# A change to a kernel

A Trainium2 kernel in raw Bass. Each change is traced through the code before it is run; then its result is given, and at the end why.

## The inputs

From the reference program:

~~~python
kernel_name = 'mk_hybrid_d1_jaxref_r4_7b71c8'
~~~

The reference program's inputs, by name, type and shape:

~~~text
L0_attn_a_x: float32 [8, 512, 256]
L0_attn_a_qkv_w: float32 [768, 256]
L0_attn_a_qkv_b: float32 [768]
L0_attn_a_out_w: float32 [256, 256]
L0_attn_a_out_b: float32 [256]
L0_attn_b_Wq: float32 [256, 256]
L0_attn_b_Wk: float32 [256, 256]
L0_attn_b_Wv: float32 [256, 256]
L0_attn_b_Wo: float32 [256, 256]
L0_ffn_Wq: float32 [256, 256]
L0_ffn_routers: float32 [255, 256]
L0_ffn_leaf_keys: float32 [256, 256]
L0_ffn_leaf_values: float32 [256, 256]
L0_ffn_Wout_w: float32 [256, 256]
L0_ffn_Wout_b: float32 [256]
~~~

## The kernel

This version passes the check below. Parts that the changes do not touch are left out, as marked.

~~~python
from contextlib import ExitStack
import numpy as np
import concourse.bass as bass
from concourse import mybir
F32 = mybir.dt.float32
BF16 = mybir.dt.bfloat16
ALU = mybir.AluOpType
ACT = mybir.ActivationFunctionType
AX_X = mybir.AxisListType.X
P = 128
BATCH, T, D = 8, 512, 256
HEADS = 16
DH = D // HEADS
PAIRS = DH // 2
TILES = T // P
KC = D // P
LEVELS = 8
LEAVES = 2 ** LEVELS
NODES = LEAVES - 1
EPS = 1e-5
THETA = 10000.0
SCALE = float(DH) ** -0.5
MASKED = -1e30
DMA = 16
GROUP = 4
GROUPS = HEADS // GROUP
COLS = 32
VALUE = DH + 1
QUERY_PARTS = (0, 0, 0, 1, 1, 2)
KEY_PARTS = (0, 1, 2, 0, 1, 0)
SPLITS = len(QUERY_PARTS)
SPLIT_ROWS = SPLITS * DH
SHIFT_ROW = SPLIT_ROWS
STACK_ROWS = SPLIT_ROWS + 1
STEPS = GROUPS * TILES
SLOTS = STEPS * GROUP
GROUP_SLOTS = SLOTS // GROUPS
LEAD = 24
SHIFT_LAG = 2
MIX_LAG = 8
OUT_LAG = MIX_LAG + 1
TURN_LAG = MIX_LAG + 4
RING = 4
SCORE_BANKS = 3
PHASES = 2 * BATCH
AHEAD = 3
FINISH = (
    ("bias_input", 0, (), 1), ("bias_input", 1, (), 3),
    ("turn_attended", 0, (18,), 19), ("turn_attended", 1, (19,), 20),
    ("project_out", 0, (21, 22), 23), ("project_out", 1, (23, 24), 25),
    ("moments", 0, (), 24), ("moments", 1, (), 26), ("spread", 0, (), 27),
    ("normalize", 0, (), 29), ("normalize", 1, (), 30),
    ("turn_normed", 0, (31,), 32), ("turn_normed", 1, (32,), 33),
    ("gates", 0, (34, 35), 36), ("gates", 1, (36, 37), 38),
    ("leaves", 0, (), 40), ("leaves", 1, (), 42), ("leaves", 2, (), 44), ("leaves", 3, (), 46), ("leaves", 4, (), 48),
    ("turn_leaves", 0, (50,), 51), ("turn_leaves", 1, (51,), 52),
    ("mix", 0, (53, 54), 55), ("mix", 1, (55, 56), 57),
)
PREPARE_PLAIN = (
    ("moments", 0, (), 0), ("moments", 1, (), 1), ("spread", 0, (), 2), ("normalize", 0, (), 4), ("normalize", 1, (), 5),
    ("turn_normed", 0, (6,), 7), ("turn_normed", 1, (7,), 8),
    ("heads_k", 0, (9, 10), 11), ("heads_k", 1, (11, 12), 13),
    ("heads_q", 0, (13, 14), 15), ("heads_q", 1, (15, 16), 17),
    ("high_k", 0, (), 11), ("rest_k", 0, (), 12), ("middle_k", 0, (), 13), ("low_k", 0, (), 14),
    ("high_k", 1, (), 13), ("rest_k", 1, (), 14), ("middle_k", 1, (), 15), ("low_k", 1, (), 16),
    ("high_q", 0, (), 15), ("rest_q", 0, (), 16), ("middle_q", 0, (), 17), ("low_q", 0, (), 18),
    ("high_q", 1, (), 17), ("rest_q", 1, (), 18), ("middle_q", 1, (), 19), ("low_q", 1, (), 20),
    ("values", 0, (SLOTS + 2, SLOTS + 3), SLOTS + 4), ("values", 1, (SLOTS + 4, SLOTS + 5), SLOTS + 6),
)
PREPARE_CAUSAL = (
    ("moments", 0, (), 0), ("moments", 1, (), 1), ("spread", 0, (), 2), ("normalize", 0, (), 4), ("normalize", 1, (), 5),
    ("turn_normed", 0, (6,), 7), ("turn_normed", 1, (7,), 8),
    ("heads_k", 0, (9, 10), 11), ("heads_k", 1, (11, 12), 13),
    ("products_k", 0, (), 12), ("products_k", 1, (), 12), ("products_k", 2, (), 14), ("products_k", 3, (), 14),
    ("heads_q", 0, (13, 14), 15), ("heads_q", 1, (15, 16), 17),
    ("rotate_k", 0, (), 17), ("rotate_k", 1, (), 17), ("high_k", 0, (), 18), ("high_k", 1, (), 18),
    ("products_q", 0, (), 18), ("products_q", 1, (), 18), ("products_q", 2, (), 19), ("products_q", 3, (), 19),
    ("rest_k", 0, (), 19), ("rest_k", 1, (), 20), ("middle_k", 0, (), 20), ("middle_k", 1, (), 21),
    ("low_k", 0, (), 21), ("low_k", 1, (), 22),
    ("rotate_q", 0, (), 24), ("rotate_q", 1, (), 24), ("high_q", 0, (), 25), ("high_q", 1, (), 25),
    ("rest_q", 0, (), 26), ("rest_q", 1, (), 27), ("middle_q", 0, (), 27), ("middle_q", 1, (), 28),
    ("low_q", 0, (), 28), ("low_q", 1, (), 29),
    ("values", 0, (SLOTS + 2, SLOTS + 3), SLOTS + 4), ("values", 1, (SLOTS + 4, SLOTS + 5), SLOTS + 6),
)
PREPARE_FIRST = (
    ("moments", 0), ("spread", 0), ("normalize", 0), ("moments", 1), ("spread", 1), ("normalize", 1),
# ... lines 87 to 91 left out
FINISH_LAST = (
# ... lines 93 to 99 left out
LEAF_LEVELS = ((0, 1, 2, 3), (4, 5), (6,), (7,), (7,))
BANK_STEPS = ("turn_attended", "project_out", "turn_normed", "gates", "turn_leaves", "mix", "heads_k", "heads_q",
              "values")
PLAIN_DMAS, CAUSAL_DMAS = 2 * SPLITS, 4 * SPLITS
EVENTS = (
    "scores_full", "max_done", "shift_full", "shift_row", "shift_sent0", "shift_sent1", "keyed_full",
    "exp_done", "causal_done", "mixed_done", "out_ready", "out_turned", "inverse_done", "attended",
    "moments_done", "spread_done", "variance", "rstd", "normed", "turned_full", "turned", "added_full",
    "x_ready", "biased", "gates_full", "gates", "level_done", "heads_full", "raw_ready", "product_done",
# ... lines 109 to 111 left out
def causal(n):
    return n >= PHASES - AHEAD or (n >= AHEAD and n % 2 == AHEAD % 2)
def element(n):
    if n >= PHASES - AHEAD:
        return n - PHASES + BATCH
    return n if n < AHEAD else (n - AHEAD) // 2 + (0 if causal(n) else AHEAD)
def alone(n):
    return n < 0 or n >= PHASES
def tiles(i, n):
    return range(2 * i, 2 * i + 2) if alone(n) else range(TILES)
def work_of(n):
    if n > 0:
        yield from ((m_slots, slot, step, i, n - 1) for step, i, m_slots, slot in FINISH)
    for m in (n, n + 1):
        if 0 < m < PHASES:
            for step, i, m_slots, slot in PREPARE_CAUSAL if causal(m) else PREPARE_PLAIN:
                if slot // SLOTS == n + 1 - m:
                    yield tuple(s % SLOTS for s in m_slots), slot % SLOTS, step, i, m
def schedule(n):
    due = {}
    for _, slot, step, i, m in sorted(work_of(n), key=lambda w: w[1]):
        due.setdefault(slot, []).append((step, i, m))
    return due
def matmul_schedule(n):
    due = {}
    for slots, _, step, i, m in sorted(work_of(n), key=lambda w: w[1]):
        for part, slot in enumerate(slots):
            due.setdefault(slot, []).append((step, i, m, part))
    return due
def score_unit(n, slot):
    n, unit = n + (slot + LEAD) // SLOTS, (slot + LEAD) % SLOTS
    return n, unit, unit // 16, unit % 16 // TILES, unit % TILES
def score_bank(n, unit):
    return (unit + n % 2) % SCORE_BANKS
def units_since(n, unit):
    before = [(p, u) for p in (n - 1, n) for u in range(SLOTS) if (p, u) < (n, unit)]
    return next(i for i, (p, u) in enumerate(reversed(before)) if score_bank(p, u) == score_bank(n, unit))
def shift_due(n, unit):
    return unit % 16 == SHIFT_LAG and 16 < n * SLOTS + unit < PHASES * SLOTS + 16
def out_due(n, slot):
    if slot % GROUP_SLOTS == (GROUP_SLOTS - GROUP + TURN_LAG) % GROUP_SLOTS and (n > 0 or slot >= TURN_LAG):
        return (slot // GROUP_SLOTS - (1 if TURN_LAG >= GROUP else 0)) % GROUPS
    return None
def work_banks():
    uses = [(step, i, 0, -1) for step, i in PREPARE_FIRST if step in BANK_STEPS]
    for n in range(PHASES + 1):
        for slot in range(-LEAD if n == 0 else 0, SLOTS if n < PHASES else 0):
            if shift_due(*score_unit(n, slot)[:2]):
                uses.append(("turn_max", n, slot))
            if slot >= 0:
                if out_due(n, slot) is not None:
                    uses.append(("turn_out", n, slot))
# ... lines 164 to 168 left out
    def __init__(self):
        self.n = dict.fromkeys(EVENTS, 0)
        self.last_read = {}
    def add(self, event, times=1):
        self.n[event] += times
    def some(self, event, back=0):
        return self.n[event] > back
    def of(self, event, back=0):
        return self.n[event] - back
    def next(self, event):
        self.add(event)
        return self.of(event)
def build(nc, x, w, out):
    with ExitStack() as ctx:
        def sb(name, shape, dt=F32):
            return ctx.enter_context(nc.sbuf_tensor(name, shape, dt))
        def bank(name, shape):
            return ctx.enter_context(nc.psum_tensor(name, shape, F32))
        def sem(name):
            return ctx.enter_context(nc.semaphore(name))
# ... lines 189 to 193 left out
        cosine = sb("cosine", [P, T])
        sine = sb("sine", [P, T])
        ident = sb("ident", [P, P])
        ident_b = sb("ident_b", [P, P], BF16)
        mask_b = sb("mask_b", [P, T], BF16)
        minus_half = sb("minus_half", [P, TILES])
        x_in = sb("x_in", [P, TILES, D])
# ... lines 201 to 205 left out
        q_stack = [sb(f"q_stack{s}", [P, HEADS, T], BF16) for s in range(2)]
        k_stack = [sb(f"k_stack{s}", [P, HEADS, T], BF16) for s in range(2)]
        v_flat = [sb(f"v_ones{s}", [P, TILES * HEADS * VALUE + COLS - VALUE]) for s in range(2)]
        def values_of(s):
            return v_flat[s][:, 0:TILES * HEADS * VALUE].rearrange("p (t h d) -> p t h d", t=TILES, h=HEADS)
# ... lines 211 to 214 left out
        scratch = sb("scratch", [P, 5, 1024])
        probs = [sb(f"probs{i}", [P, GROUP, T]) for i in range(RING)]
        out_raw = [sb(f"out_raw{i}", [P, T]) for i in range(2)]
        neg_max = [sb(f"neg_max{i}", [P, TILES, GROUP], BF16) for i in range(2)]
        shift_both = sb("shift_rows", [COLS + GROUP, T], BF16)
        shift_rows = [shift_both[COLS * i:COLS * i + GROUP, :] for i in range(2)]
        inverse = sb("inverse", [P, TILES, GROUP])
        moments = sb("moments", [P, TILES, 6])
        spread = sb("spread", [P, TILES, 2])
        variance = sb("variance", [P, TILES])
        rstd = sb("rstd", [P, TILES])
        def tiles_of(i):
            return scratch[:, i, :].rearrange("p (t n) -> p t n", t=TILES)
        def halves_of(i):
            return scratch[:, i, :].rearrange("p (c n) -> p c n", c=2)
        def staged(i, n):
            room = (x_kept, x_causal)[i // 2][:, 2 * (i % 2):2 * (i % 2) + 2, :].rearrange("p t n -> p (t n)")
            return room[:, 0:KC * n].rearrange("p (k n) -> p k n", k=KC)
# ... lines 233 to 236 left out
        def rest_of(which, m):
            return halves_of(1) if which == "q" and not causal(m) else halves_of(4)
        ps_max = [bank(f"ps_max{i}", [P, T]) for i in range(SCORE_BANKS)]
# ... lines 240 to 242 left out
        bank_of = {use: ps_work[i] for use, i in work_banks().items()}
        def by_tile(bank):
            return bank[:, :].rearrange("p (t n) -> p t n", t=2)
        def by_head(bank):
            return bank[:, :].rearrange("p (q j c) -> p q j c", q=TILES, j=GROUP)
        def as_rows(bank):
            return bank[0:GROUP, 0:T // 2].bitcast(BF16)
        on = {name: sem(name) for name in EVENTS}
        first_loaded = sem("first_loaded")
        fold_loaded = sem("fold_loaded")
        rest_loaded = sem("rest_loaded")
        zeroed = sem("zeroed")
        constants = sem("constants")
        rounded = sem("rounded")
        ones_made = sem("ones_made")
        ones_set = sem("ones_set")
        fold_full = sem("fold_full")
        leaf_sum = sem("leaf_sum")
        folded = sem("folded")
        FIRST = ("a_k", "a_q", "a_v", "a_k_bias", "a_q_bias", "a_v_bias")
        FOLD = ("ffn_q", "routers", "leaf_values", "ffn_o", "ffn_bias")
        REST = ("a_o", "b_q", "b_k", "b_v", "b_o", "a_o_bias", "cosine", "sine")
# ... lines 265 to 281 left out
        def program(core, steps, opening, closing):
            def phase(n):
                due = schedule(n)
                for slot in range(SLOTS):
                    core(n, slot)
                    for step, i, m in due.get(slot, ()):
                        if step in steps:
                            steps[step](m, i, n, bank_of.get((step, i, m, n)))
            for step, i in PREPARE_FIRST:
                if step in steps:
                    steps[step](0, i, -1, bank_of.get((step, i, 0, -1)))
            opening()
            for n in range(PHASES):
                phase(n)
            closing()
            for step, i in FINISH_LAST:
                if step in steps:
                    steps[step](PHASES - 1, i, PHASES, bank_of.get((step, i, PHASES - 1, PHASES)))
# ... lines 300 to 303 left out
        def kept(m):
            return x_kept if m < PHASES - 2 else x_moved if m < PHASES - 1 else x_plain
        @block.sync
        def _(sp):
            count = Count()
            def one(tensor, e):
                return tensor[e].rearrange("(t p) d -> p t d", p=P)
# ... lines 311 to 317 left out
                    sp.wait_ge(on["x_ready"], count.of("x_ready"))
                    sp.nop(nofuse=True)
                sp.dma_start(x_again[:, :, :], one(x, element(m))).then_inc(on["x_again"], DMA)
            def core(n, slot):
                if slot == 0:
                    if n > 0:
                        count.add("keyed_full", SLOTS)
                    else:
                        load_x(1)
                if slot == 10 and n + 2 < PHASES and not causal(n + 2):
                    load_x(n + 2)
                if slot == 40 and not causal(n):
                    load_again(n)
# ... lines 331 to 340 left out
            def stack_high(which):
                def step(m, i, n, bank):
                    count.add("high")
                    if i == 0:
                        return
                    if count.some("keyed_full"):
                        sp.wait_ge(on["keyed_full"], count.of("keyed_full"))
                        sp.nop(nofuse=True)
                    sp.wait_ge(on["high"], count.of("high"))
                    sp.nop(nofuse=True)
                    stack(m, which, 0)
                return step
            def stack_middle(which):
                def step(m, i, n, bank):
                    count.add("middle")
                    if i == 1:
                        sp.wait_ge(on["middle"], count.of("middle"))
                        sp.nop(nofuse=True)
                        stack(m, which, 1)
                return step
            def stack_low(which):
                def step(m, i, n, bank):
                    count.add("low")
                    if i == 1:
                        sp.wait_ge(on["low"], count.of("low"))
                        sp.nop(nofuse=True)
                        stack(m, which, 2)
                return step
            def normalize(m, i, n, bank):
                count.add("normed")
# ... lines 371 to 403 left out
                                 x_causal[:, some[0]:some[-1] + 1, :]).then_inc(on["stored"], DMA)
                    count.add("stored")
            def opening():
                pass
            sp.sem_inc(on["stored"], DMA)
            count.add("stored")
            load_x(0)
# ... lines 411 to 416 left out
            program(core, dict(high_k=stack_high("k"), middle_k=stack_middle("k"),
                                          low_k=stack_low("k"), high_q=stack_high("q"),
                                          middle_q=stack_middle("q"), low_q=stack_low("q"),
                                          normalize=normalize, project_out=project_out, mix=mix),
                    opening, opening)
            sp.wait_ge(on["stored"], count.of("stored") * DMA)
        @block.gpsimd
        def _(pool):
            count = Count()
            for t in (ident, mask_b):
                pool.memset(t[:, :], 0.0).then_inc(zeroed, 1)
            pool.memset(minus_half[:, :], -0.5).then_inc(zeroed, 1)
            for s in range(2):
                pool.memset(v_flat[s][:, TILES * HEADS * VALUE:], 0.0).then_inc(zeroed, 1)
                pool.memset(values_of(s)[:, :, :, DH:VALUE], 1.0).then_inc(constants, 1)
            pool.wait_ge(zeroed, 5)
            pool.affine_select(out=ident[:, :], in_=ident[:, :], compare_op=ALU.not_equal, fill=1.0, base=0,
# ... lines 434 to 438 left out
            pool.wait_ge(ones_made, 1)
            for s in range(2):
                pool.dma_start(k_stack[s][SHIFT_ROW:STACK_ROWS, :, :], ones).then_inc(ones_set, DMA)
            def send_shift(n, slot):
                n, unit, g, _, _ = score_unit(n, slot)
                if not shift_due(n, unit):
                    return
                n, g = (n, g - 1) if g else (n - 1, GROUPS - 1)
                pool.wait_ge(on["shift_row"], count.next("shift_row"))
                pool.nop(nofuse=True)
                sent = on["shift_sent0"] if g % 2 == 0 else on["shift_sent1"]
                pool.dma_start(q_stack[n % 2][SHIFT_ROW:STACK_ROWS, GROUP * g:GROUP * (g + 1), :],
                               shift_rows[g % 2]).then_inc(sent, DMA)
            def core(n, slot):
                send_shift(n, slot)
                step, r = slot // 4, slot % 4
                if r == 3:
                    count.add("exp_done", GROUP)
                    if causal(n):
                        kb = step % TILES
                        tile = probs[step % RING][:, :, P * kb:P * kb + P]
                        pool.wait_ge(on["exp_done"], count.of("exp_done"))
                        pool.nop(nofuse=True)
                        pool.affine_select(out=tile, in_=tile, compare_op=ALU.is_ge, fill=0.0, base=0,
                                           pattern=[[0, GROUP], [1, P]], channel_multiplier=-1)\
                            .then_inc(on["causal_done"], 1)
# ... lines 465 to 480 left out
            def normalize(m, i, n, bank):
                count.add("normed")
# ... lines 483 to 497 left out
            def heads(m, i, n, bank):
                if not causal(m):
                    count.add("raw_ready")
            def rotate(m, i, n, bank):
                if causal(m):
                    count.add("rotated")
# ... lines 504 to 511 left out
                return step
            def opening():
                pool.wait_ge(rest_loaded, DMA * len(REST))
                for slot in range(-LEAD, 0):
                    send_shift(0, slot)
            def closing():
                pass
            program(core, dict(bias_input=bias_input, spread=spread_step, normalize=normalize,
# ... lines 520 to 523 left out
        @block.scalar
        def _(act):
            count = Count()
            act.wait_ge(constants, 4)
            act.activation(ident_b[:, :], ident[:, :], ACT.Copy).then_inc(rounded, 1)
            act.wait_ge(first_loaded, DMA * len(FIRST))
            def core(n, slot):
                step, j = slot // GROUP, slot % GROUP
                kb = step % TILES
                q0 = P * kb if causal(n) else 0
                if j == 0:
                    if count.some("mixed_done", RING - 1):
                        act.wait_ge(on["mixed_done"], count.of("mixed_done", RING - 1))
                    count.add("mixed_done")
                act.wait_ge(on["keyed_full"], count.next("keyed_full"))
                act.activation(probs[step % RING][:, j, q0:T], ps_key[slot % 2][:, 0:T - q0], ACT.Exp,
                               scale=SCALE).then_inc(on["exp_done"], 1)
                ended = (GROUP_SLOTS - GROUP + OUT_LAG) % GROUP_SLOTS
                if slot % GROUP_SLOTS == ended and (n > 0 or slot >= GROUP_SLOTS):
                    copy_out((slot // GROUP_SLOTS - 1) % GROUPS, OUT_LAG // GROUP)
            def copy_out(g, begun):
                act.wait_ge(on["mixed_done"], count.of("mixed_done", begun))
                act.activation(out_raw[g % 2][:, :], ps_out[:, :], ACT.Copy).then_inc(on["out_ready"], 1)
            def opening():
                pass
            def closing():
                copy_out(GROUPS - 1, 0)
# ... lines 551 to 596 left out
        def _(dve):
            count = Count()
            def largest(n, slot):
                at = n, slot
                n, unit, g, j, qt = score_unit(n, slot)
                if n < PHASES:
                    keys = P * (qt + 1) if causal(n) else T
                    dve.wait_ge(on["scores_full"], count.next("scores_full"))
                    src, dst = ps_max[score_bank(n, unit)][:, 0:keys], neg_max[g % 2][:, qt, j:j + 1]
                    if causal(n):
                        dve.tensor_tensor_reduce(out=src, in0=src, in1=mask_b[:, T - keys:], scale=-1.0,
                                                 scalar=-MASKED, op0=ALU.add, op1=ALU.min, accum_out=dst)\
                           .then_inc(on["max_done"], 1)
                    else:
                        dve.tensor_reduce(out=dst, in_=src, axis=AX_X, op=ALU.max, negate=True)\
                           .then_inc(on["max_done"], 1)
                if shift_due(n, unit):
                    h, bank = (g + 1) % 2, bank_of["turn_max", *at]
                    sent = on["shift_sent0"] if h == 0 else on["shift_sent1"]
                    dve.wait_ge(on["shift_full"], count.next("shift_full"))
                    if count.some(f"shift_sent{h}"):
                        dve.wait_ge(sent, count.of(f"shift_sent{h}") * DMA)
                    count.add(f"shift_sent{h}")
                    dve.tensor_copy(shift_rows[h], as_rows(bank)).then_inc(on["shift_row"], 1)
            def divide(g, bank):
                turned = by_head(bank)
                if count.some("attended"):
                    dve.wait_ge(on["attended"], count.of("attended"))
                count.add("attended")
                dve.wait_ge(on["out_turned"], count.next("out_turned"))
                dve.reciprocal(inverse[:, :, :], turned[:, :, :, DH]).then_inc(on["inverse_done"], 1)
                dve.wait_ge(on["inverse_done"], count.next("inverse_done"))
                dst = attended[:, :, GROUP * DH * g:GROUP * DH * (g + 1)].rearrange("p q (j d) -> p q j d", j=GROUP)
                dve.tensor_tensor(dst, turned[:, :, :, 0:DH],
                                  inverse[:, :, :].unsqueeze(3).broadcast_to([P, TILES, GROUP, DH]), ALU.mult)\
                   .then_inc(on["attended"], 1)
            def core(n, slot):
                largest(n, slot)
                if out_due(n, slot) is not None:
                    divide(out_due(n, slot), bank_of["turn_out", n, slot])
            def opening():
                dve.wait_ge(fold_loaded, DMA * len(FOLD))
                dve.wait_ge(fold_full, 1)
                for c in range(KC):
                    dve.tensor_copy(gate_w[:, c, 0:NODES], ps_max[c][:, 0:NODES]).then_inc(folded, 1)
                    dve.tensor_tensor(leaf_w[:, c, :], ps_key[c][:, 0:D], attended[:, 0, :], ALU.add)\
                       .then_inc(leaf_sum, 1)
                dve.wait_ge(leaf_sum, KC)
                dve.tensor_scalar(leaf_w[:, :, :], leaf_w[:, :, :], 2.0 ** -LEVELS, None, ALU.mult).then_inc(folded, 1)
                for slot in range(-LEAD, 0):
                    largest(0, slot)
            def closing():
                divide(GROUPS - 1, bank_of["turn_out", PHASES, 0])
            def add(m, i, bank, src):
                two = slice(2 * i, 2 * i + 2)
                dst = x_causal if causal(m) else x_plain
                dve.wait_ge(on["added_full"], count.next("added_full"))
                dve.tensor_tensor(dst[:, two, :], by_tile(bank), src[:, two, :], ALU.add).then_inc(on["x_ready"], 1)
                count.add("x_ready")
# ... lines 656 to 757 left out
            def low_step(m, i, n, bank):
                count.add("low")
# ... lines 760 to 776 left out
        def _(pe):
            count = Count()
            def take(bank, event):
                if bank.name in count.last_read:
                    read, n = count.last_read[bank.name]
                    pe.wait_ge(on[read], count.of(read, count.n[read] - n))
                count.add(event)
                count.last_read[bank.name] = event, count.n[event]
            pe.wait_ge(constants, 4)
            pe.wait_ge(rounded, 1)
            pe.wait_ge(first_loaded, DMA * len(FIRST))
            def scores(n, unit, g, j, qt):
                if unit == 0:
                    held = on["stacked0"] if n % 2 == 0 else on["stacked1"]
                    count.add(f"stacked{n % 2}", CAUSAL_DMAS if causal(n) else PLAIN_DMAS)
                    pe.wait_ge(held, count.of(f"stacked{n % 2}") * DMA)
                h = GROUP * g + j
                keys = P * (qt + 1) if causal(n) else T
                back = units_since(n, unit)
                if count.some("max_done", back):
                    pe.wait_ge(on["max_done"], count.of("max_done", back))
                count.add("max_done")
                dst = ps_max[score_bank(n, unit)]
                pe.matmul(dst[:, 0:keys], q_stack[n % 2][0:SPLIT_ROWS, h, P * qt:P * qt + P],
                          k_stack[n % 2][0:SPLIT_ROWS, h, 0:keys], start=True, stop=True).then_inc(on["scores_full"], 1)
            def turn_max(g, begun, bank):
                pe.wait_ge(on["max_done"], count.of("max_done", begun))
                take(bank, "shift_row")
                for qt in range(TILES):
                    last = pe.transpose(as_rows(bank)[:, P * qt:P * qt + P], neg_max[g % 2][:, qt, :], ident_b[:, :])
                last.then_inc(on["shift_full"], 1)
            def ahead(n, slot):
                at = n, slot
                n, unit, g, j, qt = score_unit(n, slot)
                if n < PHASES:
                    scores(n, unit, g, j, qt)
                if shift_due(n, unit):
                    turn_max((g - 1) % GROUPS, SHIFT_LAG + 1 if n < PHASES else 0, bank_of["turn_max", *at])
            def by_key(n, slot):
                step, j = slot // GROUP, slot % GROUP
                g, kb = step // TILES, step % TILES
                q0 = P * kb if causal(n) else 0
                if kb == 0 and j == 0:
                    sent = on["shift_sent0"] if g % 2 == 0 else on["shift_sent1"]
                    pe.wait_ge(sent, count.next(f"shift_sent{g % 2}") * DMA)
                if count.some("exp_done", 1):
                    pe.wait_ge(on["exp_done"], count.of("exp_done", 1))
                count.add("exp_done")
                h = GROUP * g + j
                pe.matmul(ps_key[slot % 2][:, 0:T - q0], k_stack[n % 2][0:STACK_ROWS, h, P * kb:P * kb + P],
                          q_stack[n % 2][0:STACK_ROWS, h, q0:T], start=True, stop=True).then_inc(on["keyed_full"], 1)
            def mixed(n, step, begun):
                g, kb = step // TILES, step % TILES
                q0 = P * kb if causal(n) else 0
                if causal(n):
                    pe.wait_ge(on["causal_done"], count.next("causal_done"))
                else:
                    pe.wait_ge(on["exp_done"], count.of("exp_done", begun))
                if step == 0:
                    pe.wait_ge(on["values_ready"], count.of("values_ready"))
                if kb == 0:
                    if count.some("out_ready"):
                        pe.wait_ge(on["out_ready"], count.of("out_ready"))
                    count.add("out_ready")
                for j in range(GROUP):
                    at = VALUE * (HEADS * kb + GROUP * g + j)
                    last = pe.matmul(ps_out[COLS * j:COLS * j + COLS, q0:T], v_flat[n % 2][:, at:at + COLS],
                                     probs[step % RING][:, j, q0:T], start=(kb == 0), stop=(kb == TILES - 1),
                                     tile_position=(0, COLS * j))
                last.then_inc(on["mixed_done"], 1)
            def turn_out(g, bank):
                pe.wait_ge(on["out_ready"], count.of("out_ready"))
                take(bank, "attended")
                for qt in range(TILES):
                    last = pe.transpose(bank[:, P * qt:P * qt + P], out_raw[g % 2][:, P * qt:P * qt + P], ident[:, :])
                last.then_inc(on["out_turned"], 1)
            def core(n, slot):
                ahead(n, slot)
                if out_due(n, slot) is not None:
                    turn_out(out_due(n, slot), bank_of["turn_out", n, slot])
                by_key(n, slot)
                if slot % GROUP == MIX_LAG % GROUP:
                    step = (slot - MIX_LAG) // GROUP
                    if step >= 0:
                        mixed(n, step, MIX_LAG - GROUP + 1)
                    elif n > 0:
                        mixed(n - 1, step + STEPS, MIX_LAG - GROUP + 1)
            def opening():
                pe.wait_ge(fold_loaded, DMA * len(FOLD))
                for c in range(KC):
                    for k in range(KC):
                        pe.matmul(ps_max[c][:, 0:NODES], staged(0, D)[:, k, P * c:P * c + P], staged(1, NODES)[:, k, :],
                                  start=(k == 0), stop=(k == KC - 1))
                for c in range(KC):
                    for k in range(KC):
                        last = pe.matmul(ps_key[c][:, 0:D], staged(2, D)[:, k, P * c:P * c + P], staged(3, D)[:, k, :],
                                         start=(k == 0), stop=(k == KC - 1))
                last.then_inc(fold_full, 1)
                pe.wait_ge(folded, KC + 1)
                pe.wait_ge(ones_set, 2 * DMA)
                for slot in range(-LEAD, 0):
                    ahead(0, slot)
            def closing():
                for late in range(MIX_LAG // GROUP):
                    step = STEPS - MIX_LAG // GROUP + late
                    mixed(PHASES - 1, step, SLOTS - GROUP * (step + 1))
                turn_out(GROUPS - 1, bank_of["turn_out", PHASES, 0])
            def turn_tiles(src, i, bank):
                take(bank, "turned")
                for k in range(KC):
                    for t in range(2):
                        last = pe.transpose(by_tile(bank)[:, k, P * t:P * t + P], src[:, 2 * i + t, P * k:P * k + P],
                                            ident[:, :])
                last.then_inc(on["turned_full"], 1)
            def turn_attended(m, i, n, bank, parts):
                pe.wait_ge(on["attended"], count.of("attended"))
                turn_tiles(attended, i, bank)
            def turn_normed(m, i, n, bank, parts):
                pe.wait_ge(on["normed"], count.next("normed"))
                turn_tiles(normed_heads if n < m else normed_block, i, bank)
# ... lines 897 to 912 left out
            def project_out(m, i, n, bank, parts):
                rows(turned_block, weights["b_o" if causal(m) else "a_o"], i, bank, D, "x_ready", parts, "added_full")
            def gates(m, i, n, bank, parts):
                rows(turned_block, gate_w, i, bank, NODES, "gates", parts, "gates_full")
            def mix(m, i, n, bank, parts):
                rows(turned_block, leaf_w, i, bank, D, "x_ready", parts, "added_full")
            def values(m, i, n, bank, parts):
                rows(turned_heads, weights["b_v" if causal(m) else "a_v"], i, bank, D, "values_ready", parts, "values_full")
# ... lines 921 to 950 left out
def by_pairs(weight):
    inner = weight.shape[1:]
    return np.moveaxis(weight.reshape((HEADS, PAIRS, 2) + inner), (0, 1, 2), (2, 1, 0)).reshape((D,) + inner)
def by_dims(weight):
    inner = weight.shape[1:]
    return np.moveaxis(weight.reshape((HEADS // 2, 2, DH) + inner), (0, 1, 2), (2, 0, 1)).reshape((D,) + inner)
def rope_tables():
    rates = np.float32(THETA) ** (-(np.float32(2.0) * np.arange(PAIRS, dtype=np.float32)) / np.float32(DH))
    angles = np.repeat(rates.astype(np.float32), HEADS)[:, None] * np.arange(T, dtype=np.float32)[None, :]
    return np.cos(angles).astype(np.float32), np.sin(angles).astype(np.float32)
def kernel(**inputs):
# ... lines 962 to 977 left out
    w = {n[3:]: nc.dram_tensor(n, v.shape, F32, kind="ExternalInput").ap() for n, v in arrays.items()}
    out = nc.dram_tensor("out", (BATCH, T, D), F32, kind="ExternalOutput").ap()
# ... lines 980 to 982 left out
~~~

## The check

Each version is built for the chip and then run in the instruction-level simulator with its race detector on. The run must end, and the outputs must be finite and agree with the reference within bounds. A version can fail by a data race, a semaphore race, a deadlock, NaN or inf, wrong values, a read of memory that it has not written, or a refusal by the build. The simulator fills memory that was never written with NaN and refuses most reads of bytes that still belong to an earlier tile.

## Change 1, to the kernel above

~~~diff
--- before.py
+++ after.py
@@ -25,6 +25,7 @@
 GROUP = 4
 GROUPS = HEADS // GROUP
 COLS = 32
+BLOCKS = P // COLS
 VALUE = DH + 1
 QUERY_PARTS = (0, 0, 0, 1, 1, 2)
 KEY_PARTS = (0, 1, 2, 0, 1, 0)
@@ -39,48 +40,44 @@
 SHIFT_LAG = 2
 MIX_LAG = 8
 OUT_LAG = MIX_LAG + 1
-TURN_LAG = MIX_LAG + 4
+TURN_LAG = MIX_LAG + 5
 RING = 4
 SCORE_BANKS = 3
 PHASES = 2 * BATCH
 AHEAD = 3
 FINISH = (
     ("bias_input", 0, (), 1), ("bias_input", 1, (), 3),
-    ("turn_attended", 0, (18,), 19), ("turn_attended", 1, (19,), 20),
-    ("project_out", 0, (21, 22), 23), ("project_out", 1, (23, 24), 25),
-    ("moments", 0, (), 24), ("moments", 1, (), 26), ("spread", 0, (), 27),
-    ("normalize", 0, (), 29), ("normalize", 1, (), 30),
-    ("turn_normed", 0, (31,), 32), ("turn_normed", 1, (32,), 33),
-    ("gates", 0, (34, 35), 36), ("gates", 1, (36, 37), 38),
-    ("leaves", 0, (), 40), ("leaves", 1, (), 42), ("leaves", 2, (), 44), ("leaves", 3, (), 46), ("leaves", 4, (), 48),
-    ("turn_leaves", 0, (50,), 51), ("turn_leaves", 1, (51,), 52),
-    ("mix", 0, (53, 54), 55), ("mix", 1, (55, 56), 57),
+    ("turn_attended", 0, (13,), 14), ("turn_attended", 1, (14,), 15),
+    ("project_out", 0, (18, 19), 20), ("moments", 0, (), 21),
+    ("project_out", 1, (21, 22), 23), ("moments", 1, (), 23), ("spread", 0, (), 24),
+    ("normalize", 0, (), 27), ("normalize", 1, (), 28),
+    ("turn_normed", 0, (30,), 31), ("turn_normed", 1, (31,), 32),
+    ("gates", 0, (35, 37), 38), ("gates", 1, (38, 39), 40),
+    ("leaves", 0, (), 42), ("leaves", 1, (), 43), ("leaves", 2, (), 44), ("leaves", 3, (), 45), ("leaves", 4, (), 46),
+    ("turn_leaves", 0, (49,), 50), ("turn_leaves", 1, (53,), 54),
+    ("mix", 0, (58, 59), 60), ("mix", 1, (61, 62), 63),
 )
-PREPARE_PLAIN = (
-    ("moments", 0, (), 0), ("moments", 1, (), 1), ("spread", 0, (), 2), ("normalize", 0, (), 4), ("normalize", 1, (), 5),
-    ("turn_normed", 0, (6,), 7), ("turn_normed", 1, (7,), 8),
-    ("heads_k", 0, (9, 10), 11), ("heads_k", 1, (11, 12), 13),
-    ("heads_q", 0, (13, 14), 15), ("heads_q", 1, (15, 16), 17),
-    ("high_k", 0, (), 11), ("rest_k", 0, (), 12), ("middle_k", 0, (), 13), ("low_k", 0, (), 14),
-    ("high_k", 1, (), 13), ("rest_k", 1, (), 14), ("middle_k", 1, (), 15), ("low_k", 1, (), 16),
-    ("high_q", 0, (), 15), ("rest_q", 0, (), 16), ("middle_q", 0, (), 17), ("low_q", 0, (), 18),
-    ("high_q", 1, (), 17), ("rest_q", 1, (), 18), ("middle_q", 1, (), 19), ("low_q", 1, (), 20),
-    ("values", 0, (SLOTS + 2, SLOTS + 3), SLOTS + 4), ("values", 1, (SLOTS + 4, SLOTS + 5), SLOTS + 6),
+PREPARE = (
+    ("moments", 0, (), 37 - SLOTS), ("moments", 1, (), 38 - SLOTS), ("spread", 0, (), 39 - SLOTS),
+    ("normalize", 0, (), 47 - SLOTS), ("normalize", 1, (), 48 - SLOTS),
+    ("turn_normed", 0, (50 - SLOTS,), 51 - SLOTS), ("turn_normed", 1, (54 - SLOTS,), 55 - SLOTS),
+    ("heads_k", 0, (1, 2), 3), ("heads_k", 1, (3, 5), 6), ("heads_q", 0, (6, 7), 8), ("heads_q", 1, (10, 11), 12),
+    ("values", 0, (26, 27), 28), ("values", 1, (43, 45), 46),
 )
-PREPARE_CAUSAL = (
-    ("moments", 0, (), 0), ("moments", 1, (), 1), ("spread", 0, (), 2), ("normalize", 0, (), 4), ("normalize", 1, (), 5),
-    ("turn_normed", 0, (6,), 7), ("turn_normed", 1, (7,), 8),
-    ("heads_k", 0, (9, 10), 11), ("heads_k", 1, (11, 12), 13),
-    ("products_k", 0, (), 12), ("products_k", 1, (), 12), ("products_k", 2, (), 14), ("products_k", 3, (), 14),
-    ("heads_q", 0, (13, 14), 15), ("heads_q", 1, (15, 16), 17),
-    ("rotate_k", 0, (), 17), ("rotate_k", 1, (), 17), ("high_k", 0, (), 18), ("high_k", 1, (), 18),
-    ("products_q", 0, (), 18), ("products_q", 1, (), 18), ("products_q", 2, (), 19), ("products_q", 3, (), 19),
-    ("rest_k", 0, (), 19), ("rest_k", 1, (), 20), ("middle_k", 0, (), 20), ("middle_k", 1, (), 21),
-    ("low_k", 0, (), 21), ("low_k", 1, (), 22),
-    ("rotate_q", 0, (), 24), ("rotate_q", 1, (), 24), ("high_q", 0, (), 25), ("high_q", 1, (), 25),
-    ("rest_q", 0, (), 26), ("rest_q", 1, (), 27), ("middle_q", 0, (), 27), ("middle_q", 1, (), 28),
-    ("low_q", 0, (), 28), ("low_q", 1, (), 29),
-    ("values", 0, (SLOTS + 2, SLOTS + 3), SLOTS + 4), ("values", 1, (SLOTS + 4, SLOTS + 5), SLOTS + 6),
+PREPARE_PLAIN = PREPARE + (
+    ("high_k", 0, (), 3), ("rest_k", 0, (), 4), ("middle_k", 0, (), 5), ("low_k", 0, (), 6),
+    ("high_k", 1, (), 6), ("rest_k", 1, (), 7), ("middle_k", 1, (), 8), ("low_k", 1, (), 9),
+    ("high_q", 0, (), 8), ("rest_q", 0, (), 10), ("middle_q", 0, (), 11), ("low_q", 0, (), 12),
+    ("high_q", 1, (), 12), ("rest_q", 1, (), 13), ("middle_q", 1, (), 14), ("low_q", 1, (), 15),
+)
+PREPARE_CAUSAL = PREPARE + (
+    ("products_k", 0, (), 4), ("products_k", 1, (), 4), ("products_k", 2, (), 7), ("products_k", 3, (), 7),
+    ("rotate_k", 0, (), 10), ("rotate_k", 1, (), 11), ("high_k", 0, (), 11), ("high_k", 1, (), 12),
+    ("products_q", 0, (), 12), ("products_q", 1, (), 12), ("products_q", 2, (), 14), ("products_q", 3, (), 14),
+    ("rest_k", 0, (), 12), ("rest_k", 1, (), 13), ("middle_k", 0, (), 13), ("middle_k", 1, (), 14),
+    ("low_k", 0, (), 16), ("low_k", 1, (), 16), ("rotate_q", 0, (), 18), ("rotate_q", 1, (), 19),
+    ("high_q", 0, (), 19), ("high_q", 1, (), 20), ("rest_q", 0, (), 20), ("rest_q", 1, (), 21),
+    ("middle_q", 0, (), 21), ("middle_q", 1, (), 22), ("low_q", 0, (), 22), ("low_q", 1, (), 23),
 )
 PREPARE_FIRST = (
     ("moments", 0), ("spread", 0), ("normalize", 0), ("moments", 1), ("spread", 1), ("normalize", 1),
@@ -102,7 +99,7 @@
               "values")
 PLAIN_DMAS, CAUSAL_DMAS = 2 * SPLITS, 4 * SPLITS
 EVENTS = (
-    "scores_full", "max_done", "shift_full", "shift_row", "shift_sent0", "shift_sent1", "keyed_full",
+    "scores_full", "max_done", "shift_row", "shift_sent0", "shift_sent1", "keyed_full",
     "exp_done", "causal_done", "mixed_done", "out_ready", "out_turned", "inverse_done", "attended",
     "moments_done", "spread_done", "variance", "rstd", "normed", "turned_full", "turned", "added_full",
     "x_ready", "biased", "gates_full", "gates", "level_done", "heads_full", "raw_ready", "product_done",
@@ -119,14 +116,17 @@
     return n < 0 or n >= PHASES
 def tiles(i, n):
     return range(2 * i, 2 * i + 2) if alone(n) else range(TILES)
+def ready_late(m):
+    return m in (1, AHEAD, PHASES - 1)
 def work_of(n):
     if n > 0:
-        yield from ((m_slots, slot, step, i, n - 1) for step, i, m_slots, slot in FINISH)
-    for m in (n, n + 1):
-        if 0 < m < PHASES:
-            for step, i, m_slots, slot in PREPARE_CAUSAL if causal(m) else PREPARE_PLAIN:
-                if slot // SLOTS == n + 1 - m:
-                    yield tuple(s % SLOTS for s in m_slots), slot % SLOTS, step, i, m
+        yield from ((slots, slot, step, i, n - 1) for step, i, slots, slot in FINISH)
+    for m in range(max(n + 1, 1), min(n + 3, PHASES)):
+        for step, i, slots, slot in PREPARE_CAUSAL if causal(m) else PREPARE_PLAIN:
+            slots, slot = [(max(at, 0) if ready_late(m) else at) + SLOTS * (m - 1 - n) for at in slots], \
+                (max(slot, 0) if ready_late(m) else slot) + SLOTS * (m - 1 - n)
+            if 0 <= slot < SLOTS:
+                yield slots, slot, step, i, m
 def schedule(n):
     due = {}
     for _, slot, step, i, m in sorted(work_of(n), key=lambda w: w[1]):
@@ -156,8 +156,6 @@
     uses = [(step, i, 0, -1) for step, i in PREPARE_FIRST if step in BANK_STEPS]
     for n in range(PHASES + 1):
         for slot in range(-LEAD if n == 0 else 0, SLOTS if n < PHASES else 0):
-            if shift_due(*score_unit(n, slot)[:2]):
-                uses.append(("turn_max", n, slot))
             if slot >= 0:
                 if out_due(n, slot) is not None:
                     uses.append(("turn_out", n, slot))
@@ -194,7 +192,6 @@
         cosine = sb("cosine", [P, T])
         sine = sb("sine", [P, T])
         ident = sb("ident", [P, P])
-        ident_b = sb("ident_b", [P, P], BF16)
         mask_b = sb("mask_b", [P, T], BF16)
         minus_half = sb("minus_half", [P, TILES])
         x_in = sb("x_in", [P, TILES, D])
@@ -215,9 +212,8 @@
         scratch = sb("scratch", [P, 5, 1024])
         probs = [sb(f"probs{i}", [P, GROUP, T]) for i in range(RING)]
         out_raw = [sb(f"out_raw{i}", [P, T]) for i in range(2)]
-        neg_max = [sb(f"neg_max{i}", [P, TILES, GROUP], BF16) for i in range(2)]
-        shift_both = sb("shift_rows", [COLS + GROUP, T], BF16)
-        shift_rows = [shift_both[COLS * i:COLS * i + GROUP, :] for i in range(2)]
+        neg_max = [sb(f"neg_max{i}", [P, COLS], BF16) for i in range(2)]
+        shift_rows = [sb(f"shift_rows{i}", [P, COLS], BF16) for i in range(2)]
         inverse = sb("inverse", [P, TILES, GROUP])
         moments = sb("moments", [P, TILES, 6])
         spread = sb("spread", [P, TILES, 2])
@@ -245,15 +241,12 @@
             return bank[:, :].rearrange("p (t n) -> p t n", t=2)
         def by_head(bank):
             return bank[:, :].rearrange("p (q j c) -> p q j c", q=TILES, j=GROUP)
-        def as_rows(bank):
-            return bank[0:GROUP, 0:T // 2].bitcast(BF16)
         on = {name: sem(name) for name in EVENTS}
         first_loaded = sem("first_loaded")
         fold_loaded = sem("fold_loaded")
         rest_loaded = sem("rest_loaded")
         zeroed = sem("zeroed")
         constants = sem("constants")
-        rounded = sem("rounded")
         ones_made = sem("ones_made")
         ones_set = sem("ones_set")
         fold_full = sem("fold_full")
@@ -318,7 +311,21 @@
                     sp.wait_ge(on["x_ready"], count.of("x_ready"))
                     sp.nop(nofuse=True)
                 sp.dma_start(x_again[:, :, :], one(x, element(m))).then_inc(on["x_again"], DMA)
+            def send_shift(n, slot):
+                n, unit, g, _, _ = score_unit(n, slot)
+                if not shift_due(n, unit):
+                    return
+                n, g = (n, g - 1) if g else (n - 1, GROUPS - 1)
+                sp.wait_ge(on["shift_row"], count.next("shift_row"))
+                sp.nop(nofuse=True)
+                sent = on["shift_sent0"] if g % 2 == 0 else on["shift_sent1"]
+                row = q_stack[n % 2][SHIFT_ROW:STACK_ROWS, GROUP * g:GROUP * (g + 1), :]
+                row = row.rearrange("o j (t b q) -> (o j t) b q", t=TILES, b=BLOCKS)
+                for b in range(BLOCKS):
+                    sp.dma_start(row[:, b, :], shift_rows[g % 2][COLS * b:COLS * b + GROUP * TILES, :])\
+                      .then_inc(sent, DMA)
             def core(n, slot):
+                send_shift(n, slot)
                 if slot == 0:
                     if n > 0:
                         count.add("keyed_full", SLOTS)
@@ -404,6 +411,9 @@
                                  x_causal[:, some[0]:some[-1] + 1, :]).then_inc(on["stored"], DMA)
                     count.add("stored")
             def opening():
+                for slot in range(-LEAD, 0):
+                    send_shift(0, slot)
+            def closing():
                 pass
             sp.sem_inc(on["stored"], DMA)
             count.add("stored")
@@ -418,7 +428,7 @@
                                           low_k=stack_low("k"), high_q=stack_high("q"),
                                           middle_q=stack_middle("q"), low_q=stack_low("q"),
                                           normalize=normalize, project_out=project_out, mix=mix),
-                    opening, opening)
+                    opening, closing)
             sp.wait_ge(on["stored"], count.of("stored") * DMA)
         @block.gpsimd
         def _(pool):
@@ -426,6 +436,8 @@
             for t in (ident, mask_b):
                 pool.memset(t[:, :], 0.0).then_inc(zeroed, 1)
             pool.memset(minus_half[:, :], -0.5).then_inc(zeroed, 1)
+            for t in neg_max:
+                pool.memset(t[:, :], 0.0).then_inc(constants, 1)
             for s in range(2):
                 pool.memset(v_flat[s][:, TILES * HEADS * VALUE:], 0.0).then_inc(zeroed, 1)
                 pool.memset(values_of(s)[:, :, :, DH:VALUE], 1.0).then_inc(constants, 1)
@@ -439,18 +451,7 @@
             pool.wait_ge(ones_made, 1)
             for s in range(2):
                 pool.dma_start(k_stack[s][SHIFT_ROW:STACK_ROWS, :, :], ones).then_inc(ones_set, DMA)
-            def send_shift(n, slot):
-                n, unit, g, _, _ = score_unit(n, slot)
-                if not shift_due(n, unit):
-                    return
-                n, g = (n, g - 1) if g else (n - 1, GROUPS - 1)
-                pool.wait_ge(on["shift_row"], count.next("shift_row"))
-                pool.nop(nofuse=True)
-                sent = on["shift_sent0"] if g % 2 == 0 else on["shift_sent1"]
-                pool.dma_start(q_stack[n % 2][SHIFT_ROW:STACK_ROWS, GROUP * g:GROUP * (g + 1), :],
-                               shift_rows[g % 2]).then_inc(sent, DMA)
             def core(n, slot):
-                send_shift(n, slot)
                 step, r = slot // 4, slot % 4
                 if r == 3:
                     count.add("exp_done", GROUP)
@@ -512,8 +513,6 @@
                 return step
             def opening():
                 pool.wait_ge(rest_loaded, DMA * len(REST))
-                for slot in range(-LEAD, 0):
-                    send_shift(0, slot)
             def closing():
                 pass
             program(core, dict(bias_input=bias_input, spread=spread_step, normalize=normalize,
@@ -524,8 +523,6 @@
         @block.scalar
         def _(act):
             count = Count()
-            act.wait_ge(constants, 4)
-            act.activation(ident_b[:, :], ident[:, :], ACT.Copy).then_inc(rounded, 1)
             act.wait_ge(first_loaded, DMA * len(FIRST))
             def core(n, slot):
                 step, j = slot // GROUP, slot % GROUP
@@ -597,12 +594,11 @@
         def _(dve):
             count = Count()
             def largest(n, slot):
-                at = n, slot
                 n, unit, g, j, qt = score_unit(n, slot)
                 if n < PHASES:
                     keys = P * (qt + 1) if causal(n) else T
                     dve.wait_ge(on["scores_full"], count.next("scores_full"))
-                    src, dst = ps_max[score_bank(n, unit)][:, 0:keys], neg_max[g % 2][:, qt, j:j + 1]
+                    src, dst = ps_max[score_bank(n, unit)][:, 0:keys], neg_max[g % 2][:, TILES * j + qt:TILES * j + qt + 1]
                     if causal(n):
                         dve.tensor_tensor_reduce(out=src, in0=src, in1=mask_b[:, T - keys:], scale=-1.0,
                                                  scalar=-MASKED, op0=ALU.add, op1=ALU.min, accum_out=dst)\
@@ -610,14 +606,15 @@
                     else:
                         dve.tensor_reduce(out=dst, in_=src, axis=AX_X, op=ALU.max, negate=True)\
                            .then_inc(on["max_done"], 1)
+                    count.add("max_done")
                 if shift_due(n, unit):
-                    h, bank = (g + 1) % 2, bank_of["turn_max", *at]
+                    h = (g + 1) % 2
                     sent = on["shift_sent0"] if h == 0 else on["shift_sent1"]
-                    dve.wait_ge(on["shift_full"], count.next("shift_full"))
+                    dve.wait_ge(on["max_done"], count.of("max_done", SHIFT_LAG + 1 if n < PHASES else 0))
                     if count.some(f"shift_sent{h}"):
                         dve.wait_ge(sent, count.of(f"shift_sent{h}") * DMA)
-                    count.add(f"shift_sent{h}")
-                    dve.tensor_copy(shift_rows[h], as_rows(bank)).then_inc(on["shift_row"], 1)
+                    count.add(f"shift_sent{h}", BLOCKS)
+                    dve.transpose(shift_rows[h][:, :], neg_max[h][:, :]).then_inc(on["shift_row"], 1)
             def divide(g, bank):
                 turned = by_head(bank)
                 if count.some("attended"):
@@ -635,6 +632,7 @@
                 if out_due(n, slot) is not None:
                     divide(out_due(n, slot), bank_of["turn_out", n, slot])
             def opening():
+                dve.wait_ge(constants, 6)
                 dve.wait_ge(fold_loaded, DMA * len(FOLD))
                 dve.wait_ge(fold_full, 1)
                 for c in range(KC):
@@ -782,8 +780,7 @@
                     pe.wait_ge(on[read], count.of(read, count.n[read] - n))
                 count.add(event)
                 count.last_read[bank.name] = event, count.n[event]
-            pe.wait_ge(constants, 4)
-            pe.wait_ge(rounded, 1)
+            pe.wait_ge(constants, 6)
             pe.wait_ge(first_loaded, DMA * len(FIRST))
             def scores(n, unit, g, j, qt):
                 if unit == 0:
@@ -799,26 +796,18 @@
                 dst = ps_max[score_bank(n, unit)]
                 pe.matmul(dst[:, 0:keys], q_stack[n % 2][0:SPLIT_ROWS, h, P * qt:P * qt + P],
                           k_stack[n % 2][0:SPLIT_ROWS, h, 0:keys], start=True, stop=True).then_inc(on["scores_full"], 1)
-            def turn_max(g, begun, bank):
-                pe.wait_ge(on["max_done"], count.of("max_done", begun))
-                take(bank, "shift_row")
-                for qt in range(TILES):
-                    last = pe.transpose(as_rows(bank)[:, P * qt:P * qt + P], neg_max[g % 2][:, qt, :], ident_b[:, :])
-                last.then_inc(on["shift_full"], 1)
             def ahead(n, slot):
-                at = n, slot
                 n, unit, g, j, qt = score_unit(n, slot)
                 if n < PHASES:
                     scores(n, unit, g, j, qt)
-                if shift_due(n, unit):
-                    turn_max((g - 1) % GROUPS, SHIFT_LAG + 1 if n < PHASES else 0, bank_of["turn_max", *at])
             def by_key(n, slot):
                 step, j = slot // GROUP, slot % GROUP
                 g, kb = step // TILES, step % TILES
                 q0 = P * kb if causal(n) else 0
                 if kb == 0 and j == 0:
                     sent = on["shift_sent0"] if g % 2 == 0 else on["shift_sent1"]
-                    pe.wait_ge(sent, count.next(f"shift_sent{g % 2}") * DMA)
+                    count.add(f"shift_sent{g % 2}", BLOCKS)
+                    pe.wait_ge(sent, count.of(f"shift_sent{g % 2}") * DMA)
                 if count.some("exp_done", 1):
                     pe.wait_ge(on["exp_done"], count.of("exp_done", 1))
                 count.add("exp_done")
@@ -888,6 +877,7 @@
                         last = pe.transpose(by_tile(bank)[:, k, P * t:P * t + P], src[:, 2 * i + t, P * k:P * k + P],
                                             ident[:, :])
                 last.then_inc(on["turned_full"], 1)
+                return count.of("turned")
             def turn_attended(m, i, n, bank, parts):
                 pe.wait_ge(on["attended"], count.of("attended"))
                 turn_tiles(attended, i, bank)
~~~

### Trace

**Step 1. Hunks in order.**
- `BLOCKS = 4` is new. `TURN_LAG` goes from `MIX_LAG + 4` = 12 to `MIX_LAG + 5` = 13, which feeds `out_due`.
- `FINISH` is retimed. `PREPARE` moves moments, normalize and turn_normed into phase m-2 and values into phase m-1.
- `shift_full` leaves EVENTS. `ready_late` clamps negative slots for m = 1, 3, 15, and `work_of` is rewritten.
- `turn_max` leaves `work_banks`. `ident_b`, `as_rows` and `rounded` go.
- `neg_max` becomes two [128, 32] bf16 tensors, and `shift_rows` likewise.
- `send_shift` moves from the gpsimd queue to sync, with four DMAs per group.
- gpsimd zeroes `neg_max`, so `constants` reaches 6.
- The vector engine transposes instead of TensorE, and waits on `max_done`.
- TensorE loses `turn_max`, and `by_key` counts four sends. `turn_tiles` returns a number.

**Step 2. Shift path, values.** A maximum goes to column `TILES * j + qt`, which is 0 to 15. Columns 16 to 31 hold the memset zeros. The Trainium skill's VectorE page says the transpose works on independent 32×32 blocks, so `shift_rows[32b + c, q] = neg_max[32b + q, c]`. The send takes rows `COLS * b` to `COLS * b + 16` and targets `row[:, b, :]`, 16 runs of 32 at (j, t), block b. Position 128t + 32b + q of head j receives the maximum of query 128t + 32b + q. The layout is right.

The destination merges a one-partition dim: `(o j t) b q`. Whether the builder keeps the partition dim apart after that merge is not shown, so the point stays open.

**Step 3. Shift path, waits.** At unit 16(g+1)+2, `max_done` has been counted for three units of the next group. `count.of("max_done", SHIFT_LAG + 1 ...)` subtracts 3 and covers all of group g. For n = PHASES no new unit was counted and 0 is subtracted, which is also right.

Can `neg_max[h]` be overwritten too early? Group g+2 starts at unit 16g+32, that is, score slot 16g+8. Its `scores_full` follows, in TensorE order, `by_key` at slot 16g, which waits on `shift_sent`, and that follows `shift_row`. This is ordered.

`shift_rows[h]` is rewritten after `sent` reaches every previous send: 4 × 16 = 64 for the first, 128 for the second. The four DMAs share a semaphore, but both waiters ask for the full total, so partial counts do no harm.

**Step 4. Constants.** The passing code waited for 4 on `constants`; two more memsets make 6. The vector engine waits for 6 in `opening` before its first `largest`, and TensorE waits for 6. ScalarE loses its wait together with the copy of `ident` to `ident_b` that it guarded. The printed ScalarE lines read no other constant. `rounded` has no waiter left.

**Step 5. Preparation order.** For m = n+2, moments land in phase m-2 at slot 37. Causal 5 uses element 1, finished in phase 2, and is prepared in phase 3. Causal 3 uses element 0, finished in phase 1, and 15 uses element 7 from plain phase 12, finished in phase 13; both are clamped to phase m-1. Slots 28 and 46 of phase m-1 fill `v_flat[m % 2]`, whose last mixing, of phase m-2, is issued by slot 4 of phase m-1. How load_x, keep and move order `x_in` and `x_kept` is left out and is not judged.

**Step 6. TURN_LAG and `out_due`.** SLOTS = 64 and GROUP_SLOTS = 16. Before, (16 - 4 + 12) % 16 = 8, so `turn_out` fell at slots 24, 40, 56 and slot 8 of the next phase. Now (16 - 4 + 13) % 16 = 9: slots 25, 41, 57, 9. In phase 0, slot 9 is excluded because 9 < 13, so the first is slot 25, group 25 // 16 - 1 = 0.

`turn_out` waits: `pe.wait_ge(on["out_ready"], count.of("out_ready"))`. What does the count hold at slot 25? It grows in `mixed` when `kb == 0`:
~~~python
if count.some("out_ready"):
    pe.wait_ge(on["out_ready"], count.of("out_ready"))
count.add("out_ready")
~~~
`core` calls `mixed` at slots with `slot % 4 == 0`, step (slot - 8) / 4.
- Slot 8: step 0, kb 0, count 0 to 1, no wait.
- Slots 12, 16, 20: steps 1 to 3, no change.
- Slot 24: step 4, kb 0; waits for `out_ready` ≥ 1, then count becomes 2.
- Slot 25: `turn_out(0)` waits for `out_ready` ≥ 2.

At the old slot 24, `core` ran `turn_out` before `mixed`, so the count was still 1 and the wait asked for group 0 alone.

**Step 7. Can `out_ready` reach 2?** Its only printed increment is in `copy_out`: `.then_inc(on["out_ready"], 1)`. ScalarE calls it where `slot % 16 == (16 - 4 + 9) % 16 = 5`, in phase 0 from slot 16 on: slot 21 for group 0, slot 37 for group 1. The second call waits for `mixed_done` at `count.of("mixed_done", 2)`. At slot 37, ScalarE has counted ten steps (0 to 9), so it needs 8, that is, steps 0 to 7. Steps 5, 6 and 7 are issued by TensorE at slots 28, 32 and 36, behind the wait at slot 25.

ScalarE stops sooner still: its exponential at slot 25 waits for `keyed_full` from `by_key(0, 25)`, which `core` issues after `turn_out`. So ScalarE never reaches slot 37. TensorE waits for ScalarE and ScalarE waits for TensorE.

Could ScalarE's retimed work supply the missing increment? Step 4 took `out_ready` to group 1's accumulation, and only copying `ps_out` after steps 4 to 7 is tied to it. `closing` also calls `copy_out`, but after every phase. Nothing releases the wait.

**Step 8. Remaining places.** `turn_attended` at slot 13 follows the divide at slot 9. `send_shift` on sync waits only for `shift_row` of the same or an earlier slot, so it adds no cycle. The returned count in `turn_tiles` is ignored by the printed callers.

**Step 9. Weighing.** The partition merge in `send_shift` is an open question about the builder. The stall at phase 0, slot 25 follows from printed lines alone, is independent of timing, and is met in the first phase before any output of attention is turned. The forecast is a hang: `turn_out` waits for an `out_ready` that counts the next group, whose mixing lies behind it on the same queue.

Verdict before the run: it deadlocks (chance of passing: 3 in 100).

### Result

The version was refused by the build.

~~~text
AssertionError: Cannot rearrange SBTensorHandle or PSumTensorHandle across different partitions
  line 427, in _: program(core, dict(high_k=stack_high("k"), middle_k=stack_middle("k"),
  line 286, in program: opening()
  line 415, in opening: send_shift(0, slot)
  line 323, in send_shift: row = row.rearrange("o j (t b q) -> (o j t) b q", t=TILES, b=BLOCKS)
~~~

## Trying a fix

The assertion forbids a rearrange across partitions. Line 415, `opening`, reaches line 323 of `send_shift`, added by the change: `(o j t)` merges `o`, the one-partition dim of `q_stack`, with the free dims j and t. Step 2 left this open. The repair has to keep `o` apart: `o (j t) b q` still merges validly, since j steps 512 elements, four t steps of 128. Indexing block b gives [1, 16, 32] against a [16, 32] source, as the passing send gave [1, 4, 512] against [4, 512]. The stall of steps 6 and 7 lies behind it: at `TURN_LAG` 13, `turn_out` in `core` must discount the one group already begun. Returning to 12 would put `turn_out` in slots 8 and 40, beside `heads_q` and `gates` consumers, so the count is mended.

~~~diff
--- before.py
+++ after.py
@@ -321,7 +321,7 @@
                 sent = on["shift_sent0"] if g % 2 == 0 else on["shift_sent1"]
                 row = q_stack[n % 2][SHIFT_ROW:STACK_ROWS, GROUP * g:GROUP * (g + 1), :]
-                row = row.rearrange("o j (t b q) -> (o j t) b q", t=TILES, b=BLOCKS)
+                row = row.rearrange("o j (t b q) -> o (j t) b q", t=TILES, b=BLOCKS)
                 for b in range(BLOCKS):
-                    sp.dma_start(row[:, b, :], shift_rows[g % 2][COLS * b:COLS * b + GROUP * TILES, :])\
+                    sp.dma_start(row[:, :, b, :], shift_rows[g % 2][COLS * b:COLS * b + GROUP * TILES, :])\
                       .then_inc(sent, DMA)
             def core(n, slot):
@@ -834,6 +834,6 @@
                                      tile_position=(0, COLS * j))
                 last.then_inc(on["mixed_done"], 1)
-            def turn_out(g, bank):
-                pe.wait_ge(on["out_ready"], count.of("out_ready"))
+            def turn_out(g, begun, bank):
+                pe.wait_ge(on["out_ready"], count.of("out_ready", begun))
                 take(bank, "attended")
                 for qt in range(TILES):
@@ -843,5 +843,5 @@
                 ahead(n, slot)
                 if out_due(n, slot) is not None:
-                    turn_out(out_due(n, slot), bank_of["turn_out", n, slot])
+                    turn_out(out_due(n, slot), 1, bank_of["turn_out", n, slot])
                 by_key(n, slot)
                 if slot % GROUP == MIX_LAG % GROUP:
@@ -870,5 +870,5 @@
                     step = STEPS - MIX_LAG // GROUP + late
                     mixed(PHASES - 1, step, SLOTS - GROUP * (step + 1))
-                turn_out(GROUPS - 1, bank_of["turn_out", PHASES, 0])
+                turn_out(GROUPS - 1, 0, bank_of["turn_out", PHASES, 0])
             def turn_tiles(src, i, bank):
                 take(bank, "turned")
~~~

The partition dim stays alone, so the assertion should go. In `core`, every `turn_out` comes one slot after a `mixed` with `kb == 0`, so subtracting 1 names its own group; in `closing` no later group has begun, so 0 is right. The work-bank uses stay in TensorE order. The remaining risk is the retimed preparation, whose waits and scratch buffers rest on left-out lines, and the new vector transpose. Chance of passing: 57 in 100.

The patched version passed the check.

The four indices of `row[:, :, b, :]` and the run past the assertion fit the `o (j t) b q` named above. The run confirms that the build accepts the patched send and that the whole ends without a race or deadlock, though it was not run on a chip. The patch cures the fault for the check and keeps the change. The stall was never reached, so the `turn_out` hunk is not proven alone. Its literal 1 fits `TURN_LAG` 13 and would be wrong at 12. `turn_out` could instead take its count from `TURN_LAG`.

## Why change 1 failed

In a `rearrange` of a slice of an `SBTensorHandle` or `PSumTensorHandle` the partition dim may not be merged with free dims, even at size 1; the build's message is the ground. Before the change, the send passed its slice without a rearrange.

A second rule decides the stall that lies behind the refusal: a wait may count only increments that need nothing queued behind it. In the passing kernel `turn_out` came in `core` before the `mixed` that counts the next group.

The refusal is met while the program is being built, at slot -6, where unit 18 first makes `shift_due` true.

On a chip. The build refuses this version, so no program exists and nothing reaches a chip.

The trace in hindsight. Step 2 reached the line and left it as "not shown". The printed pattern `(o j t)`, with the partition dim `o` in a merged group, should have made refusal a strong suspicion, though the exact check is seen only in the message. Step 9 ranked the stall above this question and forecast a hang, although a refusal in the build comes before any instruction runs.

The hang of steps 6 and 7 was not run. By the printed lines it holds: at slot 25 `count.of("out_ready")` is 2, while the second `copy_out` lies at slot 37.

To carry over. When a change adds a `rearrange` on an SBUF or PSUM slice, check that the pattern merges the partition dim with no free dim, even when it has size 1, and settle that before ranking any fault met at run time.
